# A change to a kernel

A Trainium2 kernel in raw Bass. Each change is traced through the code before it is run; then its result is given, and at the end why.

## The inputs

From the reference program:

~~~python
kernel_name = 'mk_macaron_d1_jaxref_r8_33ad34'
_drawn_inputs = setup_inputs
def setup_inputs(seed: int=0):
    np.random.seed(seed)
    _w = jnp.asarray
    def _L0_attn_setup():
        import jax, jax.numpy as jnp
        import numpy as np
        D_MODEL = 256
        NUM_HEADS = 16
        HEAD_DIM = D_MODEL // NUM_HEADS
        SCALE = HEAD_DIM ** (-0.5)
        ALPHA = 1.0
        key = jax.random.key(seed)
        ks = jax.random.split(key, 9)
        B, T = (2, 256)
        s = 0.02
        w = lambda k: jax.random.normal(k, (D_MODEL, D_MODEL), jnp.float32) * s
        b = lambda k: jax.random.normal(k, (D_MODEL,), jnp.float32) * s
        return {'x': jax.random.normal(ks[0], (B, T, D_MODEL), jnp.float32), 'q_w': w(ks[1]), 'q_b': b(ks[2]), 'k_w': w(ks[3]), 'k_b': b(ks[4]), 'v_w': w(ks[5]), 'v_b': b(ks[6]), 'o_w': w(ks[7]), 'o_b': b(ks[8])}
    _L0_attn_in = _L0_attn_setup()
    def _L0_ffn_setup():
        import jax, jax.numpy as jnp
        import numpy as np
        TOPK = 2
        NORM_TOPK = True
        SCALE = 1.0
        EPS = 1e-09
        key = jax.random.key(seed)
        ks = jax.random.split(key, 9)
        h, i, E = (256, 128, 16)
        std = 0.02
        return {'x': jax.random.normal(ks[0], (1, 256, h), jnp.float32), 'Wr': jax.random.normal(ks[1], (E, h), jnp.float32) * std, 'bias': jnp.zeros((E,), jnp.float32), 'Wg': jax.random.normal(ks[2], (E, h, i), jnp.float32) * std, 'Wu': jax.random.normal(ks[3], (E, h, i), jnp.float32) * std, 'Wd': jax.random.normal(ks[4], (E, i, h), jnp.float32) * std, 'sWg': jax.random.normal(ks[5], (h, i), jnp.float32) * std, 'sWu': jax.random.normal(ks[6], (h, i), jnp.float32) * std, 'sWd': jax.random.normal(ks[7], (i, h), jnp.float32) * std}
    _L0_ffn_in = _L0_ffn_setup()
    _d = {'L0_attn_x': _L0_attn_in['x'], 'L0_attn_q_w': _L0_attn_in['q_w'], 'L0_attn_q_b': _L0_attn_in['q_b'], 'L0_attn_k_w': _L0_attn_in['k_w'], 'L0_attn_k_b': _L0_attn_in['k_b'], 'L0_attn_v_w': _L0_attn_in['v_w'], 'L0_attn_v_b': _L0_attn_in['v_b'], 'L0_attn_o_w': _L0_attn_in['o_w'], 'L0_attn_o_b': _L0_attn_in['o_b'], 'L0_ffn_Wr': _L0_ffn_in['Wr'], 'L0_ffn_bias': _L0_ffn_in['bias'], 'L0_ffn_Wg': _L0_ffn_in['Wg'], 'L0_ffn_Wu': _L0_ffn_in['Wu'], 'L0_ffn_Wd': _L0_ffn_in['Wd'], 'L0_ffn_sWg': _L0_ffn_in['sWg'], 'L0_ffn_sWu': _L0_ffn_in['sWu'], 'L0_ffn_sWd': _L0_ffn_in['sWd']}
    _x0 = _d['L0_attn_x']
    _d['L0_attn_x'] = jax.random.normal(jax.random.fold_in(jax.random.key(seed), 1), (2, 512, 256), dtype=_x0.dtype)
    del _x0
    return _d
def setup_inputs(seed=0):
    import zlib
    import numpy as np
    out = dict(_drawn_inputs(seed))
    spreads = {'L0_ffn_bias': (0.0, 0.8)}
    factors = {'L0_attn_q_w': 8.0,
     'L0_attn_q_b': 64.0,
     'L0_attn_k_w': 8.0,
     'L0_attn_k_b': 22.548,
     'L0_attn_v_b': 8.0,
     'L0_attn_o_b': 2.954,
     'L0_ffn_Wr': 7.39,
     'L0_ffn_Wg': 6.784,
     'L0_ffn_Wu': 6.694,
     'L0_ffn_Wd': 6.69,
     'L0_ffn_sWg': 4.845,
     'L0_ffn_sWu': 4.753,
     'L0_ffn_sWd': 4.769}
    for name, (base, spread) in spreads.items():
        noise = np.random.default_rng([zlib.crc32(name.encode()), seed]).standard_normal(out[name].shape)
        drawn = base * np.exp(spread * noise) if base else spread * noise
        out[name] = jnp.asarray(drawn.astype(out[name].dtype))
    for name, factor in factors.items():
        out[name] = (out[name] * factor).astype(out[name].dtype)
    return out
~~~

## The kernel

This version passes the check below. Parts that the changes do not touch are left out, as marked.

~~~python
from contextlib import ExitStack
import concourse.bass as bass
from concourse import mybir
ALU = mybir.AluOpType
ACT = mybir.ActivationFunctionType
AX = mybir.AxisListType
F32 = mybir.dt.float32
F32R = mybir.dt.float32r
BF16 = mybir.dt.bfloat16
I32 = mybir.dt.int32
U32 = mybir.dt.uint32
P = 128
NEG = -3.0e38
def macaron_kernel(nc, x, q_w, k_w, v_w, o_w, qk_b, v_b, o_b, r_w, r_b, experts, masks, out):
    B, SEQ, D = x.shape
    E = experts.shape[0] - 1
    F = experts.shape[2] // 6
    N = B * SEQ
    NT = N // P
    KT = D // P
    NP_ = NT // 2
    H, HD = 16, 16
    QT = SEQ // P
    NB = (2 * N + E * (P - 1)) // P
    G = 4
    NG = B * H // G
    RING = 4
    XRING = 8
    PEEL = 5
    EPS_LN, EPS_TOP = 1e-5, 1e-9
    WE = KT * 2 * F + D
    GU = 2 * F
    XW = D + 1
    NOWHERE = 1 << 29
    STK = 6 * HD
    STM = STK + 2
    STD = STM + 6
    VW = HD + 1
    assert (P, KT, F, NB, QT) == (128, 2, 128, 31, 4)
    x_v = x.rearrange("b (t p) d -> p (b t) d", p=P)
    out_v = out.rearrange("b (t p) d -> p (b t) d", p=P)
    slots_x = nc.dram_tensor("slots_x", (NB * P, XW), F32, kind="Internal").ap()
    results = nc.dram_tensor("results", (2 * 2 * N, D), F32, kind="Internal").ap()
    parts_d = nc.dram_tensor("parts_d", (2, KT, B, 3, P, SEQ), BF16, kind="Internal").ap()
    with ExitStack() as ctx:
        def sb(name, shape, dt=F32, to=ctx):
            return to.enter_context(nc.sbuf_tensor(name, shape, dt))
        def sem(name):
            return ctx.enter_context(nc.semaphore(name))
        bank = [ctx.enter_context(nc.psum_tensor(f"bank{i}", [P, 512], F32)) for i in range(8)]
        wh = sb("wh", [P, E + 1, WE], F32R)
        r0 = ExitStack()
        w_raw = sb("w_raw", [P, E + 1, WE], F32, r0)
        r0.close()
        wl = sb("wl", [P, E + 1, WE], F32R)
        rw = [sb(f"rw_{i}", [P, KT, E], F32R) for i in "hl"]
        rw_s = sb("rw_s", [P, KT, E])
        res = sb("res", [P, NT, D])
        xn = sb("xn", [P, NT, XW])
        att = xn
        to_row = sb("to_row", [P, 4, NT], I32)
        ident = sb("ident", [P, P])
        ident_b = sb("ident_b", [P, P], BF16)
# ... lines 64 to 69 left out
        warm = sb("warm", [P, 8])
        eps = sb("eps", [P, 1])
        dec = sb("dec", [P, SEQ])
        hide = sb("hide", [P, P], BF16)
        rows_k = sb("rows_k", [6, SEQ], BF16)
        rows_q = sb("rows_q", [8, SEQ], BF16)
        qkb = sb("qkb", [P, 2, KT])
        vb = sb("vb", [P, D])
        ob = sb("ob", [P, D])
        rb = sb("rb", [P, E])
        dn = sb("dn", [P, E])
        kk = sb("kk", [P, NT])
        lt = sb("lt", [P, E, E], BF16)
        bno = sb("bno", [1, NB])
        mx = sb("mx", [P, NT])
        rsum = sb("rsum", [P, NT])
        top = sb("top", [P, 2, NT])
        fst = sb("fst", [P, NT])
        gate = sb("gate", [P, 2, NT])
        nblk = sb("nblk", [P, E])
        base = sb("base", [P, E])
        incl = sb("incl", [1, E])
        bex = sb("bex", [1, NB])
        bexi = sb("bexi", [1, NB + 1], I32)
        slot = sb("slot", [P, 2, NT], U32)
        r1 = ExitStack()
        xnT = [sb(f"xnT_{i}", [P, KT, N], F32R, r1) for i in "hl"]
        r1.close()
        r1 = ExitStack()
        sb("below_wa", [P, 2 * KT * N], F32, r1)
        r0 = ExitStack()
        wa_raw = [sb(f"wa_raw{j}", [P, KT, D], F32, r0) for j in "qkv"]
        r0.close()
        wa_l = [sb(f"wa{j}_l", [P, KT, D], F32R, r1) for j in "qkv"]
        wa = [[sb(f"wa{j}_h", [P, KT, D], F32R, r1), wa_l[j]] for j in range(3)]
        r1.close()
        ct = [sb(f"ct{i}", [P, 1280]) for i in range(6)]
        r2 = ExitStack()
        r0 = ExitStack()
        place_k = sb("place_k", [6, SEQ], F32, r0)
        place_q = sb("place_q", [8, SEQ], F32, r0)
        r0.close()
        yg = [sb(f"yg{i}", [P, 2, D], F32, r2) for i in range(4)]
        r0 = ExitStack()
        yg += [sb(f"yg{i}", [P, 2, D], F32, r0) for i in range(4, NT)]
        r0.close()
        xb = [sb(f"xb{i}", [P, XW], F32, r2) for i in range(4)]
        yi = [sb(f"yi{i}", [P, 1], U32, r2) for i in range(2 * RING)]
        xT = [[sb(f"xT{j}_{i}", [P, KT, P], F32R, r2) for i in "hl"] for j in range(2)]
        sg = [sb(f"sg{i}", [P, F], F32, r2) for i in range(2)]
        hm = [sb(f"hm{i}", [P, F], F32, r2) for i in range(2)]
        hT = [[sb(f"hT{j}_{i}", [P, P], F32R, r2) for i in "hl"] for j in range(2)]
        ysb = [sb(f"ysb{i}", [P, D], F32, r2) for i in range(RING)]
        zeros = sb("zeros", [P, XW], F32, r2)
        lgT = sb("lgT", [E, N], F32, r2)
        lg = sb("lg", [P, NT, E], F32, r2)
        pr = sb("pr", [P, NT, E], F32, r2)
        tmp = sb("tmp", [P, NT, E], F32, r2)
        oh = sb("oh", [P, 2, NT, E], F32, r2)
        ohs = sb("ohs", [P, NT, E], BF16, r2)
        big = sb("big", [P, NB * E], F32, r2)
        iota_i = sb("iota_i", [P, 512], I32, r2)
        r2.close()
        r3 = ExitStack()
        sb("below_xo", [P, 4 * G * SEQ], BF16, r3)
        xo = [sb(f"xo_{i}", [P, KT, SEQ], F32R, r3) for i in "hl"]
        r3.close()
        stk_k, stk_q = [], []
        for i in range(3):
            stk_k.append(sb(f"stk_k{i}", [STD, G, SEQ], BF16))
            stk_q.append(sb(f"stk_q{i}", [STD, G, SEQ], BF16))
        r4 = ExitStack()
        negm = [sb(f"negm{i}", [P, 2, G * QT], BF16, r4) for i in range(2)]
        mmax = [sb(f"mmax{i}", [P, G * QT], F32, r4) for i in range(2)]
        mT = [sb(f"mT{i}", [2 * G * QT, P], BF16, r4) for i in range(2)]
        rc = sb("rc", [P, QT, G], F32, r4)
        r3 = ExitStack()
        pq = [sb(f"pq{i}", [P, 512], F32, r3) for i in range(2)]
        part = [sb(f"part{j}", [P, 3, SEQ], BF16, r3) for j in range(3)]
        for t in (0, NT // 2):
            part.append(xn[:, t:t + 4, :].rearrange("p t d -> p (t d)")[:, 0:3 * SEQ // 2].bitcast(BF16)
                        .rearrange("p (i t) -> p i t", i=3))
        r3.close()
        r3 = ExitStack()
        osb = [sb(f"osb{i}", [P, 512], F32, r3) for i in range(2)]
        wo_h = sb("wo_h", [P, KT, D], F32R, r3)
        r0 = ExitStack()
        wo_raw = sb("wo_raw", [P, KT, D], F32, r0)
        r0.close()
        wo = [wo_h, sb("wo_l", [P, KT, D], F32R, r3)]
        r3.close()
        r4.close()
        sb("below_v", [P, 3584], F32)
        r5 = ExitStack()
        V = sb("V", [P, NT, H * VW + 16], F32, r5)
        r5.close()
        xb += [sb(f"xb{i}", [P, XW]) for i in range(4, XRING)]
        s_x = [sem(f"s_x{r}") for r in range(NP_)]
        s_small = sem("s_small")
        s_rws = sem("s_rws")
        s_const = sem("s_const")
        s_w = [sem(f"s_w{q}") for q in range(E + 1)]
        s_whi = sem("s_whi")
        s_wlo_v = sem("s_wlo_v")
        s_rw = sem("s_rw")
        s_zero = sem("s_zero")
        s_fill = sem("s_fill")
        s_dv = sem("s_dv")
        s_pool = sem("s_pool")
        s_mv = sem("s_mv")
        s_dev = sem("s_dev")
        s_xn = sem("s_xn")
        s_tr = sem("s_tr")
        s_thi = sem("s_thi")
        s_tlo = sem("s_tlo")
        s_rt = sem("s_rt")
        s_lt = sem("s_lt")
        s_lr = sem("s_lr")
        s_lg = sem("s_lg")
        s_ex = sem("s_ex")
        s_oh = sem("s_oh")
        s_cnt = sem("s_cnt")
        s_rk = sem("s_rk")
        s_slot = sem("s_slot")
        s_bex = sem("s_bex")
        s_sc = [sem(f"s_sc{i}") for i in range(4)]
        s_to = sem("s_to")
        s_xb = [sem(f"s_xb{i}") for i in range(XRING)]
        s_xt = sem("s_xt")
        s_xth = sem("s_xth")
# ... lines 200 to 253 left out
        EARLY = 8
        NJ = NT + NB
        t_tiles = [(0,), (3, 1), (2,)]
        ct_at = {0: 0, 3: 512, 1: 640, 2: 1024}
        LEAD = 6
# ... lines 259 to 261 left out
        NH = B * H
        def three(eng, to, xs, ws, ins):
            terms = [(k, a, b) for k in range(KT) for a, b in ((0, 0), (0, 1), (1, 0))] if ins is None else ins
            for i, (k, a, b) in enumerate(terms):
                mm = eng.matmul(to, xs(k, a), ws(k, b), start=i == 0, stop=i == len(terms) - 1)
            return mm
        turns = [(n, r) for n in (0, 1) for r in range(NT // 2)]
        turns += [(2, 0), (2, 1), (3, 0), (3, 1), (2, 2), (2, 3), (3, 2), (3, 3)]
        def number(n, r):
            return turns.index((n, r)) + 1
        def turn_bank(n, r):
            return bank[r % 2 + (2 if n == 3 and r < 2 else 0)]
        def turned(n, r, i):
            to, at = (xo, 2 * P * r) if n == 2 and r < 2 else (xnT, 2 * P * r)
            return to[i][:, :, at:at + 2 * P]
        def landed(f, b):
            r = b % XRING
            return s_xb[r], 16 * (f * ((NB - r + XRING - 1) // XRING) + b // XRING + 1)
        def over_blocks(step):
            for b in range(NB + 3):
                step(b, [0 <= b - k < NB for k in range(4)])
        block = ctx.enter_context(nc.Block())
        @block.sync
        def _(sp):
            def load_x(r):
                sp.dma_start(res[:, 2 * r:2 * r + 2, :], x_v[:, 2 * r:2 * r + 2, :]).then_inc(s_x[r], 16)
            def load_expert(q):
                sp.dma_start(w_raw[:, order[q], :], experts[order[q]]).then_inc(s_w[q], 16)
            for r in range(NP_):
                load_x(r)
            sp.dma_start(rw_s[:], r_w).then_inc(s_rws, 16)
            sp.dma_start(rb[:], r_b.partition_broadcast(P)).then_inc(s_small, 16)
            sp.dma_start(qkb[:], qk_b).then_inc(s_small, 16)
            sp.dma_start(vb[:], v_b.partition_broadcast(P)).then_inc(s_small, 16)
            sp.dma_start(ob[:], o_b.partition_broadcast(P)).then_inc(s_small, 16)
            load_expert(0)
            sp.wait_ge(s_zero, 3)
            sp.dma_start(slots_x.rearrange("(p a) d -> p a d", p=P),
                         zeros[:, None, :].to_broadcast([P, NB, XW])).then_inc(s_fill, 16)
            at = SEQ + 1 + P
            sp.wait_ge(s_place, 2)
            for to in (place_k[0:3, :], place_q[5:8, :]):
                sp.dma_start(to[0:2, :], masks[0:2, at:at + SEQ]).then_inc(s_msk, 16)
                sp.dma_start(to[2:3, :], masks[6:7, at:at + SEQ]).then_inc(s_msk, 16)
            for q in range(1, EARLY + 3):
                load_expert(q)
            for q, (gate_sem, count) in zip(range(EARLY + 3, E + 1, 2), ((s_to, 2), (s_sc[0], 8 * NT), (s_to, 3))):
                sp.wait_ge(gate_sem, count)
                load_expert(q)
                load_expert(q + 1)
            def blocks(f):
                def load(b):
                    sp.dma_start(xb[b % XRING][:], slots_x[b * P:(b + 1) * P, :]).then_inc(s_xb[b % XRING], 16)
                for i in range(4):
                    sp.wait_ge(s_sc[i], 16 * NT // 2 * (f + 1))
                for b in range(XRING):
                    load(b)
                if f == 0:
                    for j, w in enumerate((q_w, k_w, v_w)):
                        sp.dma_start(wa_raw[j][:], w).then_inc(s_was[j], 16)
                    sp.dma_start(dec[:], masks[:, 0:SEQ]).then_inc(s_dcy, 16)
                for b in range(XRING, NB):
# ... lines 324 to 326 left out
            def load_results(f):
                for r in range(RING):
                    sp.wait_ge(s_ys[r], 16 * ((NB - r + RING - 1) // RING) * (f + 1))
                rows_v = results.rearrange("(f k t p) d -> f t p k d", f=2, k=2, p=P)
                for t in range(NT):
                    sp.dma_start(yg[t][:], rows_v[f, t]).then_inc(s_yg[t], 16)
            def attention():
                def store_parts(it):
                    sp.wait_ge(s_pl, it + 1)
                    c, m, op = it // 4, it // 2 % 2, it % 2
                    sp.dma_start(parts_d[op, m, c].rearrange("i p t -> p i t"), part[it % 5][:])\
                        .then_inc(s_pd[it], 16)
                def load_stacks(g):
# ... lines 340 to 346 left out
                    for op, stk in ((1, stk_k), (0, stk_q)):
                        row = 0
                        for a, n in ((0, 3), (1, 2), (2, 1)):
                            src = parts_d[op, hg // 2, c].rearrange("i (d h) t -> d i h t", d=HD)
                            src = src[:, :, hg % 2 * G:(hg % 2 + 1) * G, :].rearrange("d i h t -> d i (h t)")
                            src = src[:, a:a + 1, :].to_broadcast([HD, n, G * SEQ]) if op else src[:, 0:n, :]
                            dst = stk[g % 3][row:row + n * HD, :, :].rearrange("p h t -> p (h t)")
                            sp.dma_start(dst, src).then_inc(s_stk[g % 3], 16)
                            row += n * HD
                def decay_rows(i):
                    for to, own in ((stk_k[i][STM:STD, :, :], rows_k), (stk_q[i][STK:STD, :, :], rows_q)):
                        n = own.shape[0]
                        sp.dma_start(to, own[:, None, :].to_broadcast([n, G, SEQ])).then_inc(s_dec, 16)
                def store_maxima(g):
                    sp.wait_ge(s_mts, g + 1)
                    dst = stk_k[g % 3][STK:STM, :, :].rearrange("a u (i t) -> a (u i) t", t=P)
                    sp.dma_start(dst, mT[g % 2][:]).then_inc(s_mr[g % 2], 16)
# ... lines 364 to 374 left out
                store_maxima(0)
                load_stacks(2)
                store_maxima(1)
                for g in range(3, NG):
                    load_stacks(g)
                    store_maxima(g - 1)
                store_maxima(NG - 1)
            blocks(0)
            load_results(0)
            attention()
            blocks(1)
            load_results(1)
            for t in range(NT):
                sp.wait_ge(s_cmb, NT + t + 1)
                sp.dma_start(out_v[:, t, :], res[:, t, :]).then_inc(s_out, 16)
            sp.wait_ge(s_out, 16 * NT)
        @block.gpsimd
        def _(pool):
            steps = [0]
            def link(ins):
                steps[0] += 1
                ins.then_inc(s_pool, 1)
                pool.wait_ge(s_pool, steps[0])
            pool.memset(eps[:], EPS_LN).then_inc(s_zero, 1)
            pool.memset(zeros[:, 0:D], 0.0).then_inc(s_zero, 1)
            pool.memset(zeros[:, D:XW].bitcast(I32), NOWHERE).then_inc(s_zero, 1)
            link(pool.memset(place_k[:], -1.0))
            link(pool.memset(place_q[:], 1.0))
            pool.affine_select(out=place_k[:], in_=place_k[:], compare_op=ALU.not_equal, fill=-1.0 * P, base=-5,
                               pattern=[[0, SEQ]], channel_multiplier=1).then_inc(s_place, 1)
            pool.affine_select(out=place_q[:], in_=place_q[:], compare_op=ALU.not_equal, fill=1.0 * P, base=-4,
                               pattern=[[0, SEQ]], channel_multiplier=1).then_inc(s_place, 1)
            link(pool.memset(ident[:], 0.0))
            pool.affine_select(out=ident[:], in_=ident[:], compare_op=ALU.not_equal, fill=1.0, base=0,
                               pattern=[[-1, P]], channel_multiplier=1).then_inc(s_const, 1)
            link(pool.iota(iota_i[:, 0:E], pattern=[[-1, E]], base=E, channel_multiplier=0))
            link(pool.tensor_copy(dn[:], iota_i[:, 0:E]))
            link(pool.iota(iota_i[:, 0:NT], pattern=[[P, NT]], base=0, channel_multiplier=0))
            link(pool.tensor_copy(kk[:], iota_i[:, 0:NT]))
            link(pool.iota(iota_i[0:1, 0:NB], pattern=[[P, NB]], base=0, channel_multiplier=0))
            link(pool.tensor_copy(bno[:], iota_i[0:1, 0:NB]))
            link(pool.memset(lt[:], float(P)))
            link(pool.affine_select(out=lt[:], in_=lt[:], compare_op=ALU.is_gt, fill=0.0, base=0,
                                    pattern=[[1, E], [-1, E]], channel_multiplier=0))
            link(pool.memset(ones_b[:], 1.0))
            link(pool.affine_select(out=below_b[:], in_=ones_b[:], compare_op=ALU.is_gt, fill=0.0, base=0,
                                    pattern=[[1, P]], channel_multiplier=-1))
            pool.tensor_copy(ident_b[:], ident[:]).then_inc(s_const, 1)
            link(pool.iota(to_row[:], pattern=[[P, 4 * NT]], base=0, channel_multiplier=1))
            link(pool.memset(hide[:], 0.0))
            pool.affine_select(out=hide[:], in_=hide[:], compare_op=ALU.is_ge, fill=NEG, base=0,
                               pattern=[[1, P]], channel_multiplier=-1).then_inc(s_hide, 1)
            def scatter(f):
                for k in range(2):
                    for half in range(2):
                        tiles = range(half * NT // 2, (half + 1) * NT // 2)
                        if k:
                            pool.wait_ge(s_sc[half], 16 * len(tiles) * (f + 1))
                        elif half == 0:
                            pool.wait_ge(s_xn, NP_ * (2 * f + 1))
                        pool.tensor_copy(xn[:, tiles[0]:tiles[-1] + 1, D].bitcast(I32),
                                         to_row[:, 2 * f + k, tiles[0]:tiles[-1] + 1]).then_inc(s_to, 1)
                        pool.wait_ge(s_to, 4 * f + 2 * k + half + 1)
                        pool.wait_ge(s_slot, 2 * f + k + 1)
                        if f == 0 and k == 0 and half == 0:
                            pool.wait_ge(s_fill, 16)
                        for t in tiles:
                            where = bass.IndirectOffsetOnAxis(ap=slot[:, k, t:t + 1], axis=0)
                            pool.indirect_dma_start(slots_x, where, xn[:, t, :], None)\
                                .then_inc(s_sc[2 * k + half], 16)
            def scatter_results(f):
                def step(b, live):
                    if live[0]:
                        pool.wait_ge(*landed(f, b))
                        pool.tensor_copy(yi[b % (2 * RING)][:], xb[b % XRING][:, D:XW].bitcast(U32)).then_inc(s_yi, 1)
                    if live[3]:
                        c = b - 3
                        pool.wait_ge(s_ye, f * NB + c + 1)
                        pool.wait_ge(s_yi, f * NB + c + 1)
                        where = bass.IndirectOffsetOnAxis(ap=yi[c % (2 * RING)][:], axis=0)
                        pool.indirect_dma_start(results, where, ysb[c % RING][:], None, bounds_check=4 * N - 1,
                                                oob_is_err=False).then_inc(s_ys[c % RING], 16)
                over_blocks(step)
            pool.wait_ge(s_small, 64)
            pool.tensor_scalar(qkb[:, 0, :], qkb[:, 0, :], HD ** -0.5, None, ALU.mult).then_inc(s_qkb, 1)
            scatter(0)
            scatter_results(0)
            pool.wait_ge(s_xt, NB)
            pool.memset(V[:], 1.0).then_inc(s_vone, 1)
            for it in range(8):
                pool.wait_ge(s_pm, it + 1)
                pool.tensor_tensor(part[it % 5][:, 2, :], pq[it % 2][:], part[it % 5][:, 1, :], ALU.subtract)\
                    .then_inc(s_pl, 1)
            for t in range(NT):
                pool.tensor_tensor(res[:, t, :], res[:, t, :], ob[:], ALU.add).then_inc(s_resb, 1)
            for it in range(3, 8):
                pool.wait_ge(s_pd[it], 16)
            raw = wo_raw[:]
            pool.dma_start(raw, o_w).then_inc(s_wos, 16)
            pool.wait_ge(s_wos, 16)
            link(pool.tensor_copy(wo[0][:], raw))
            pool.tensor_tensor(wo[1][:], raw, wo[0][:].bitcast(F32), ALU.subtract).then_inc(s_wo, 1)
            scatter(1)
            scatter_results(1)
        @block.scalar
        def _(act):
            loads = [0]
            def load_table(func):
                act.activation(warm[:, loads[0]:loads[0] + 1], eps[:], func)
                loads[0] += 1
            def split_high(q):
                act.wait_ge(s_w[q], 16)
                act.activation(wh[:, order[q], :], w_raw[:, order[q], :], ACT.Copy).then_inc(s_whi, 1)
            def deviation(n, r):
                act.wait_ge(s_mv, NP_ * n + r + 1)
                act.activation(dev[:, 2 * r:2 * r + 2], mv[:, 2 * r:2 * r + 2, 1], ACT.Sqrt, bias=eps[:])\
                    .then_inc(s_dev, 1)
            def turn_high(n, r):
                act.wait_ge(s_tr, number(n, r))
                src = turn_bank(n, r)[:].rearrange("p (k t) -> p k t", k=KT)
                act.activation(turned(n, r, 0), src, ACT.Copy).then_inc(s_thi, 1)
            def hidden(j, par, first):
                act.wait_ge(s_gu, j + 1)
                if not first:
                    act.wait_ge(s_hm, j - 1)
                act.activation(sg[par][:], bank[2 + par][:, 0:F], ACT.Silu).then_inc(s_sg, 1)
            def hidden_high(j, par, first):
                act.wait_ge(s_ht, j + 1)
                if not first:
                    act.wait_ge(s_y, j - 1)
                act.activation(hT[par][0][:], bank[4 + par][:, 0:P], ACT.Copy).then_inc(s_hth, 1)
            def logits_out(f, i):
                act.wait_ge(s_rt, 2 * f + i + 1)
                act.activation(lgT[:, i * 512:(i + 1) * 512], bank[4 + i][0:E, :], ACT.Copy).then_inc(s_lt, 1)
            def ffn(f):
# ... lines 510 to 522 left out
                        split_high(EARLY + i)
                if f == 0:
                    act.wait_ge(s_msk, 64)
                    act.activation(rows_k[:], place_k[:], ACT.Copy).then_inc(s_row, 1)
                    act.activation(rows_q[:], place_q[:], ACT.Copy).then_inc(s_row, 1)
                def step(b, live):
                    j = f * NJ + NT + b
                    if live[0]:
                        act.wait_ge(s_xt, f * NB + b + 1)
                        if b < 2:
                            act.wait_ge(s_gu, j - 1)
                        act.activation(xT[b % 2][0][:], bank[b % 2][:, 0:D].rearrange("p (k t) -> p k t", k=KT),
                                       ACT.Copy).then_inc(s_xth, 1)
                    if live[1]:
                        hidden(j - 1, (j - 1) % 2, False)
                    if live[2]:
                        hidden_high(j - 2, j % 2, False)
                over_blocks(step)
                if f == 0:
                    for j in range(3):
                        act.wait_ge(s_was[j], 16)
                        act.activation(wa[j][0][:], wa_raw[j][:], ACT.Copy, scale=1.0 if j else HD ** -0.5)\
                            .then_inc(s_wah, 1)
            act.wait_ge(s_zero, 2)
            load_table(ACT.Sqrt)
            for r in range(NP_ + 2):
                if r < NP_:
                    deviation(0, r)
                if r == 2:
                    act.wait_ge(s_rws, 16)
                    act.activation(rw[0][:], rw_s[:], ACT.Copy).then_inc(s_rw, 1)
                if r >= 2:
                    turn_high(0, r - 2)
            split_high(0)
            logits_out(0, 0)
            logits_out(0, 1)
            ffn(0)
            def part_high(it):
                m, op = it // 2 % 2, it % 2
                act.wait_ge(s_qk, it + 1)
                if it >= 5:
                    act.wait_ge(s_pd[it - 5], 16)
                act.activation(part[it % 5][:, 0, :], bank[2 + it % 2][:], ACT.Identity, bias=qkb[:, op, m:m + 1])\
                    .then_inc(s_ph, 1)
            load_table(ACT.Sqrt)
            act.wait_ge(s_qkb, 1)
            for r in range(3):
# ... lines 570 to 572 left out
            def part_middle(it):
                act.wait_ge(s_pr, it + 1)
                act.activation(part[it % 5][:, 1, :], pq[it % 2][:], ACT.Copy).then_inc(s_pm, 1)
# ... lines 576 to 592 left out
            def out_of_v(g):
                act.wait_ge(s_pv, g + 1)
                if g >= 2:
                    act.wait_ge(s_otr, g - 1)
                if g == 0:
                    for it in range(3, 8):
                        act.wait_ge(s_pd[it], 16)
                act.activation(osb[g % 2][:], bank[6][:], ACT.Copy).then_inc(s_ot, 1)
# ... lines 601 to 624 left out
        def _(pe):
            def turn(n, r):
                if r >= 2 and n < 2:
                    pe.wait_ge(s_tlo, number(n, r - 2))
                for k in range(KT):
                    for t in range(2):
                        mm = pe.transpose(turn_bank(n, r)[:, (2 * k + t) * P:(2 * k + t + 1) * P],
                                          xn[:, 2 * r + t, k * P:(k + 1) * P], ident[:])
                mm.then_inc(s_tr, 1)
            def rows(t):
                return lambda k, a: xnT[a][:, k, t * P:(t + 1) * P]
            def gate_up(j, par, first, xs, ws):
                if not first:
                    pe.wait_ge(s_hm, j - 1)
                three(pe, bank[2 + par][:, 0:GU], xs, ws, None).then_inc(s_gu, 1)
            def hidden_turn(j, par, first):
                pe.wait_ge(s_hm, j + 1)
                if not first:
                    pe.wait_ge(s_htl, j - 1)
                pe.transpose(bank[4 + par][:, 0:P], hm[par][:], ident[:]).then_inc(s_ht, 1)
            def down(j, par, wd):
                pe.wait_ge(s_htl, j + 1)
                three(pe, bank[6 + par][:, 0:D], lambda k, a: hT[par][a][:], lambda k, b: wd(b),
                      [(0, 0, 0), (0, 0, 1), (0, 1, 0)]).then_inc(s_y, 1)
            def logits(n, r):
                pe.wait_ge(s_tlo, number(n, r))
                mm = three(pe, bank[4 + r // 2][0:E, r % 2 * 2 * P:(r % 2 + 1) * 2 * P],
                           lambda k, a: rw[a][:, k, :],
                           lambda k, b: xnT[b][:, k, 2 * r * P:2 * (r + 1) * P], None)
                if r % 2:
                    mm.then_inc(s_rt, 1)
            def logits_turn(f, i):
                pe.wait_ge(s_lt, 2 * f + i + 1)
                for t in range(4 * i, 4 * i + 4):
                    mm = pe.transpose(bank[6][:, t * E:(t + 1) * E], lgT[:, t * P:(t + 1) * P], ident[0:E, 0:E])
                mm.then_inc(s_lr, 1)
            def ffn(f):
# ... lines 662 to 675 left out
                def w_s(k, b):
                    return (wh, wl)[b][:, E, k * GU:(k + 1) * GU]
                for i in range(NT + 2):
# ... lines 679 to 683 left out
                    if 0 <= i - 2 < NT:
                        if i - 2 >= 2:
                            pe.wait_ge(s_ysh, f * NT + i - 3)
                        down(j - 2, j % 2, lambda b: (wh, wl)[b][:, E, KT * GU:WE])
                pe.wait_ge(s_ysh, (f + 1) * NT)
                if f == 0:
# ... lines 690 to 693 left out
                def step(b, live):
# ... lines 695 to 700 left out
                    if live[0]:
                        pe.wait_ge(*landed(f, b))
                        if b < 2 and f:
                            pe.wait_ge(s_xtl, n - 1)
                        for k in range(KT):
                            mm = pe.transpose(bank[b % 2][:, k * P:(k + 1) * P],
                                              xb[b % XRING][:, k * P:(k + 1) * P], ident[:])
# ... lines 708 to 714 left out
                    if live[3]:
                        if f or b >= 5:
                            pe.wait_ge(s_ye, n - 4)
                        down(j - 3, (j - 3) % 2, lambda c: whl[c][:, bass.ds(at[b - 3] + KT * GU, D)])
                over_blocks(step)
            pe.wait_ge(s_const, 1)
# ... lines 721 to 730 left out
            def v_products(tiles):
                for t in tiles:
                    if t >= QT:
                        pe.wait_ge(s_v, t - QT + 1)
                    three(pe, bank[v_bank[t]][:, 0:D], rows(t), lambda k, b: wa[2][b][:, k, :], None)\
                        .then_inc(s_vp, 1)
            def qk_product(it):
                c, m, op = it // 4, it // 2 % 2, it % 2
                if it >= 2:
                    pe.wait_ge(s_pr, it - 1)
                three(pe, bank[2 + it % 2][:], lambda k, a: wa[op][a][:, k, m * P:(m + 1) * P],
                      lambda k, b: xnT[b][:, k, c * SEQ:(c + 1) * SEQ], None).then_inc(s_qk, 1)
            def score(n, i):
                g, u, num = n // G, n % G, QT * n + QT - 1 - i
                if n % G == 0 and i == QT - 1:
                    pe.wait_ge(s_stk[g % 3], 96 * (g // 3 + 1))
                if num >= 3:
                    pe.wait_ge(s_max, num - 2)
                pe.matmul(bank[s_bank[num % 3]][:, 0:(i + 1) * P], stk_k[g % 3][0:STK, u, i * P:(i + 1) * P],
                          stk_q[g % 3][0:STK, u, 0:(i + 1) * P], start=True, stop=True).then_inc(s_s, 1)
            def scores_t(n, i):
# ... lines 752 to 762 left out
                n_d = len(tiles)
                pe.matmul(to[:, 0:n_d * P], ident_b[:], hide[:, None, :].to_broadcast([P, n_d, P]), start=False,
                          stop=True, skip_group_check=True).then_inc(s_st, 1)
            def maxima_turn(g):
                pe.wait_ge(s_nm, g + 1)
                if g >= 3:
                    pe.wait_ge(s_att, g - 2)
                pe.transpose(bank[7][:].bitcast(BF16)[0:2 * G * QT, 0:P], negm[g % 2][:].rearrange("p a n -> p (a n)"),
                             ident_b[:]).then_inc(s_mt, 1)
# ... lines 772 to 786 left out
            def out_turn(g):
                pe.wait_ge(s_ot, g + 1)
                pe.wait_ge(s_mts, min(g + 3, NG))
                if g >= 1:
                    pe.wait_ge(s_att, g)
                for i in range(QT):
                    mm = pe.transpose(bank[7][:, i * P:(i + 1) * P], osb[g % 2][:, i * P:(i + 1) * P], ident[:])
                mm.then_inc(s_otr, 1)
# ... lines 795 to 817 left out
            def project(t):
                if t >= 2:
                    pe.wait_ge(s_res2, t - 1)
                own = (lambda k, a: xo[a][:, k, t * P:(t + 1) * P]) if t < QT else rows(t)
                three(pe, bank[o_bank[t // QT][t % 2]][:, 0:D], own, lambda k, b: wo[b][:, k, :], None)\
                    .then_inc(s_o, 1)
            for n in range(G - LEAD, NH + G):
# ... lines 825 to 876 left out
        def _(dve):
            steps = [0]
            def link(ins):
                steps[0] += 1
                ins.then_inc(s_dv, 1)
                dve.wait_ge(s_dv, steps[0])
            def split_low(q):
                e = order[q]
                dve.wait_ge(s_whi, q + 1)
                dve.tensor_tensor(wl[:, e, :], w_raw[:, e, :], wh[:, e, :].bitcast(F32), ALU.subtract)\
                    .then_inc(s_wlo_v, 1)
            def statistics(r):
                for t in (2 * r, 2 * r + 1):
                    ins = dve.bn_stats(stats[:, t, :], res[:, t, :])
                link(ins)
                for t in (2 * r, 2 * r + 1):
                    ins = dve.bn_aggr(mv[:, t, :], stats[:, t, :])
                ins.then_inc(s_mv, 1)
            def normal_rows(n, r):
                dve.wait_ge(s_dev, NP_ * n + r + 1)
                link(dve.reciprocal(rstd[:, 2 * r:2 * r + 2], dev[:, 2 * r:2 * r + 2]))
                for t in (2 * r, 2 * r + 1):
                    ins = dve.tensor_scalar(xn[:, t, 0:D], res[:, t, :], mv[:, t, 0:1], rstd[:, t:t + 1],
                                            ALU.subtract, ALU.mult)
                ins.then_inc(s_xn, 1)
            def turn_low(n, r):
                dve.wait_ge(s_thi, number(n, r))
                src = turn_bank(n, r)[:].rearrange("p (k t) -> p k t", k=KT)
                dve.tensor_tensor(turned(n, r, 1), src, turned(n, r, 0).bitcast(F32), ALU.subtract).then_inc(s_tlo, 1)
            def over_e(a):
                return a.unsqueeze(2).to_broadcast([P, NT, E])
            def over_t(a):
                return a[:, None, :].to_broadcast([P, NT, E])
            def route(f):
                dve.wait_ge(s_lr, 2 * f + 2)
                if f == 0:
                    dve.wait_ge(s_const, 2)
                    dve.wait_ge(s_small, 64)
                tt, red = dve.tensor_tensor, dve.tensor_reduce
                link(tt(lg[:], bank[6][:, 0:NT * E].rearrange("p (t e) -> p t e", e=E), over_t(rb[:]), ALU.add))
                link(red(mx[:], lg[:], AX.X, ALU.max))
                tt(lg[:], lg[:], over_e(mx[:]), ALU.subtract).then_inc(s_lg, 1)
                dve.wait_ge(s_ex, f + 1)
                for k in range(2):
                    src = pr
                    if k:
                        link(dve.scalar_tensor_tensor(out=lg[:].rearrange("p t e -> p (t e)"),
                                                      in0=oh[:, 0].rearrange("p t e -> p (t e)"), scalar=-4.0,
                                                      in1=pr[:].rearrange("p t e -> p (t e)"), op0=ALU.mult,
                                                      op1=ALU.add))
                        src = lg
                    link(red(top[:, k, :], src[:], AX.X, ALU.max))
                    link(tt(tmp[:], src[:], over_e(top[:, k, :]), ALU.is_equal))
                    link(tt(tmp[:], tmp[:], over_t(dn[:]), ALU.mult))
                    link(red(fst[:], tmp[:], AX.X, ALU.max))
                    link(tt(oh[:, k], over_t(dn[:]), over_e(fst[:]), ALU.is_equal))
                tt(ohs[:], oh[:, 0], oh[:, 1], ALU.add).then_inc(s_oh, 1)
                link(red(mx[:], pr[:], AX.X, ALU.add))
                link(dve.reciprocal(rsum[:], mx[:]))
                dve.wait_ge(s_cnt, f + 1)
                cnt = big[:, 0:E * NT].rearrange("p (e k) -> p e k", k=NT)
                link(tt(cnt, bank[4][:, 0:E].unsqueeze(2).to_broadcast([P, E, NT]),
                        kk[:, None, :].to_broadcast([P, E, NT]), ALU.is_gt))
                link(red(nblk[:], cnt, AX.X, ALU.add))
                before = big[:, 0:E * E].rearrange("p (e g) -> p e g", g=E)
                link(tt(before, nblk[:, None, :].to_broadcast([P, E, E]), lt[:], ALU.mult))
                link(red(base[:], before, AX.X, ALU.add))
                dve.wait_ge(s_rk, f + 1)
# ... lines 945 to 950 left out
                ends = big[0:1, 0:NB * (E - 1)].rearrange("p (b e) -> p b e", e=E - 1)
                link(tt(ends, incl[:, None, 0:E - 1].to_broadcast([1, NB, E - 1]),
                        bno[:].unsqueeze(2).to_broadcast([1, NB, E - 1]), ALU.is_le))
                with nc.allow_low_precision(reason="sums of whole numbers, exact in float32"):
                    link(red(bex[:], ends, AX.X, ALU.add))
                dve.tensor_scalar(bexi[:, 0:NB], bex[:], float(WE), None, ALU.mult).then_inc(s_bex, 1)
                link(tt(top[:], top[:], rsum[:, None, :].to_broadcast([P, 2, NT]), ALU.mult))
                link(tt(fst[:], top[:, 0, :], top[:, 1, :], ALU.add))
                link(dve.tensor_scalar(fst[:], fst[:], EPS_TOP, None, ALU.add))
                link(dve.reciprocal(rsum[:], fst[:]))
                link(dve.scalar_tensor_tensor(out=gate[:], in0=top[:], scalar=0.5,
                                              in1=rsum[:, None, :].to_broadcast([P, 2, NT]),
                                              op0=ALU.mult, op1=ALU.mult))
            def times_up(j, par, first):
                dve.wait_ge(s_sg, j + 1)
                if not first:
                    dve.wait_ge(s_ht, j - 1)
                dve.tensor_tensor(hm[par][:], sg[par][:], bank[2 + par][:, F:GU], ALU.mult).then_inc(s_hm, 1)
            def hidden_low(j, par):
                dve.wait_ge(s_hth, j + 1)
                dve.tensor_tensor(hT[par][1][:], bank[4 + par][:, 0:P], hT[par][0][:].bitcast(F32), ALU.subtract)\
                    .then_inc(s_htl, 1)
            def ffn(f):
# ... lines 974 to 987 left out
                def step(b, live):
                    j = f * NJ + NT + b
                    if live[0]:
                        dve.wait_ge(s_xth, f * NB + b + 1)
                        dve.tensor_tensor(xT[b % 2][1][:], bank[b % 2][:, 0:D].rearrange("p (k t) -> p k t", k=KT),
                                          xT[b % 2][0][:].bitcast(F32), ALU.subtract).then_inc(s_xtl, 1)
                    if live[1]:
# ... lines 995 to 1003 left out
                over_blocks(step)
                dve.wait_ge(s_ysh, NT * (f + 1))
                if f == 0:
                    for j in range(3):
                        dve.wait_ge(s_wah, j + 1)
                        dve.scalar_tensor_tensor(out=wa[j][1][:], in0=wa_raw[j][:], scalar=1.0 if j else HD ** -0.5,
                                                 in1=wa[j][0][:].bitcast(F32), op0=ALU.mult, op1=ALU.subtract)\
                            .then_inc(s_wap, 1)
            def combine(f, r, ks=(0, 1)):
                for k in ks:
                    for t in (2 * r, 2 * r + 1):
                        if k == 0:
                            dve.wait_ge(s_yg[t], 16 * (f + 1))
                        else:
                            dve.wait_ge(s_cm0, NT * f + t + 1)
                        dve.scalar_tensor_tensor(out=res[:, t, :], in0=yg[t][:, k, :],
                                                 scalar=gate[:, k, t:t + 1], in1=res[:, t, :], op0=ALU.mult,
                                                 op1=ALU.add).then_inc((s_cm0, s_cmb)[k], 1)
            def loaded(r):
                dve.wait_ge(s_x[r], 16)
            def router_low():
                dve.wait_ge(s_rw, 1)
                dve.tensor_tensor(rw[1][:], rw_s[:], rw[0][:].bitcast(F32), ALU.subtract).then_inc(s_rw, 1)
            for r in range(NP_ + 2):
                if r < NP_:
                    loaded(r)
                    statistics(r)
                if 1 <= r <= NP_:
                    normal_rows(0, r - 1)
                if r == NP_:
                    router_low()
                if r >= 2:
                    turn_low(0, r - 2)
            split_low(0)
            ffn(0)
            def part_rest(it):
                m, op = it // 2 % 2, it % 2
                dve.wait_ge(s_ph, it + 1)
                if it >= 2:
                    dve.wait_ge(s_pl, it - 1)
                dve.scalar_tensor_tensor(out=pq[it % 2][:], in0=bank[2 + it % 2][:], scalar=qkb[:, op, m:m + 1],
                                         in1=part[it % 5][:, 0, :], op0=ALU.add, op1=ALU.subtract)\
                    .then_inc(s_pr, 1)
            def v_rows(tiles):
                for t in tiles:
                    dve.wait_ge(s_vp, t + 1)
                    to = V[:, t, 0:H * VW].rearrange("p (h w) -> p h w", w=VW)[:, :, 0:HD]
                    dve.tensor_tensor(to, bank[v_bank[t]][:, 0:D].rearrange("p (h w) -> p h w", w=HD),
                                      vb[:].rearrange("p (h w) -> p h w", w=HD), ALU.add).then_inc(s_v, 1)
# ... lines 1053 to 1080 left out
            def maximum(n, i):
                g, num = n // G, QT * n + QT - 1 - i
                dve.wait_ge(s_s, num + 1)
                w = (i + 1) * P
                s_i = bank[s_bank[num % 3]][:, 0:w]
                dve.tensor_tensor_reduce(s_i, s_i, dec[:, SEQ - w:SEQ], 1.0, NEG,
                                         ALU.add, ALU.max, mmax[g % 2][:, n % G * QT + i:n % G * QT + i + 1])\
                    .then_inc(s_max, 1)
            def negated(g):
                if g >= 2:
                    dve.wait_ge(s_mt, g - 1)
                dve.wait_ge(s_max, QT * G * (g + 1))
                link(dve.tensor_scalar(negm[g % 2][:, 0, :], mmax[g % 2][:], -1.0, None, ALU.mult))
                dve.scalar_tensor_tensor(out=negm[g % 2][:, 1, :], in0=mmax[g % 2][:], scalar=-1.0,
                                         in1=negm[g % 2][:, 0, :], op0=ALU.mult, op1=ALU.subtract)\
                    .then_inc(s_nm, 1)
            def normalise(g):
                c, hg = g // 4, g % 4
                if g == 0:
                    dve.wait_ge(s_pd[3], 16)
                    dve.wait_ge(s_pd[4], 16)
                dve.wait_ge(s_otr, g + 1)
                src = bank[7][:].rearrange("p (i u w) -> p i u w", i=QT, w=32)
                link(dve.reciprocal(rc[:], src[:, :, :, HD]))
                to = att[:, c * QT:(c + 1) * QT, hg * G * HD:(hg + 1) * G * HD].rearrange("p i (u w) -> p i u w", w=HD)
                dve.tensor_tensor(to, src[:, :, :, 0:HD], rc[:].unsqueeze(3).to_broadcast([P, QT, G, HD]), ALU.mult)\
                    .then_inc(s_att, 1)
            def maxima_out(n):
                if n % G == 0 and G <= n <= NH:
                    g = n // G - 1
                    dve.wait_ge(s_mt, g + 1)
                    if g >= 2:
                        dve.wait_ge(s_mr[g % 2], 16 * (g // 2))
                    dve.tensor_copy(mT[g % 2][:], bank[7][:].bitcast(BF16)[0:2 * G * QT, 0:P]).then_inc(s_mts, 1)
# ... lines 1115 to 1124 left out
            def projected(r):
                for t in (2 * r, 2 * r + 1):
                    dve.wait_ge(s_o, t + 1)
                    dve.tensor_tensor(res[:, t, :], bank[o_bank[t // QT][t % 2]][:, 0:D], res[:, t, :], ALU.add)\
                        .then_inc(s_res2, 1)
                dve.wait_ge(s_res2, 2 * r + 2)
# ... lines 1131 to 1166 left out
_INS = ["x", "q_w", "k_w", "v_w", "o_w", "qk_b", "v_b", "o_b", "r_w", "r_b", "experts", "masks"]
def _by_partition(a):
    return a.reshape(-1, P, a.shape[1]).transpose(1, 0, 2)
def _masks():
    import numpy as np
    p, c = np.arange(P)[:, None], np.arange(512)[None]
    behind = np.where(c - 384 <= p, c - 384.0 - p, NEG)
    diagonal = np.where(p <= c[:, :P], p - 1.0 * c[:, :P], NEG)
    rows = np.zeros((P, 512))
    tile = c[0] // P
    rows[0] = -(c[0] % P + 1)
    rows[1] = -P * np.maximum(tile - 1, 0)
    rows[2] = -P * (tile == 3)
    rows[3:6], rows[6], rows[7] = 1, tile == 0, tile == 1
    return np.concatenate([behind, p - 127.0, diagonal, rows], axis=1).astype(np.float32)
def _heads_inside(a):
    b = a.reshape(a.shape[:-1] + (-1, 8, 16))
    return b.swapaxes(-1, -2).reshape(a.shape)
def kernel(**inputs):
# ... lines 1186 to 1188 left out
    a = {name.removeprefix("L0_"): np.asarray(v) for name, v in inputs.items()}
    given = {"x": a["attn_x"], "v_b": a["attn_v_b"], "o_b": a["attn_o_b"], "r_b": a["ffn_bias"]}
    for i in "qkvo":
        given[f"{i}_w"] = _by_partition(a[f"attn_{i}_w"].T)
    given["q_w"], given["k_w"] = (_heads_inside(given[f"{i}_w"]) for i in "qk")
    given["r_w"] = _by_partition(a["ffn_Wr"].T)
    given["qk_b"] = np.stack([_heads_inside(a[f"attn_{i}_b"]).reshape(-1, P) for i in "qk"]).transpose(2, 0, 1)
    g, u, d = (np.concatenate([a[f"ffn_W{i}"], a[f"ffn_sW{i}"][None]]) for i in "gud")
    n = len(g)
    gu = np.stack([w.reshape(n, -1, P, w.shape[2]) for w in (g, u)], axis=3)
# ... lines 1199 to 1203 left out
    for name in _INS:
        arrays[f"in_{name}"] = v = np.ascontiguousarray(given[name])
        args.append(nc.dram_tensor(f"in_{name}", v.shape, mybir.dt.from_np(v.dtype), kind="ExternalInput").ap())
    args.append(nc.dram_tensor("out", given["x"].shape, F32, kind="ExternalOutput").ap())
# ... lines 1208 to 1211 left out
~~~

## The check

Each version is built for the chip and then run in the instruction-level simulator with its race detector on. The run must end, and the outputs must be finite and agree with the reference within bounds. A version can fail by a data race, a semaphore race, a deadlock, NaN or inf, wrong values, a read of memory that it has not written, or a refusal by the build. The simulator fills memory that was never written with NaN and refuses most reads of bytes that still belong to an earlier tile.

## Change 1, to the kernel above

~~~diff
--- before.py
+++ after.py
@@ -103,6 +103,10 @@
         wa_l = [sb(f"wa{j}_l", [P, KT, D], F32R, r1) for j in "qkv"]
         wa = [[sb(f"wa{j}_h", [P, KT, D], F32R, r1), wa_l[j]] for j in range(3)]
         r1.close()
+        r6 = ExitStack()
+        sb("below_zeros", [P, 2 * KT * N], F32, r6)
+        zeros = sb("zeros", [P, 11, XW], F32, r6)
+        r6.close()
         ct = [sb(f"ct{i}", [P, 1280]) for i in range(6)]
         r2 = ExitStack()
         r0 = ExitStack()
@@ -120,7 +124,6 @@
         hm = [sb(f"hm{i}", [P, F], F32, r2) for i in range(2)]
         hT = [[sb(f"hT{j}_{i}", [P, P], F32R, r2) for i in "hl"] for j in range(2)]
         ysb = [sb(f"ysb{i}", [P, D], F32, r2) for i in range(RING)]
-        zeros = sb("zeros", [P, XW], F32, r2)
         lgT = sb("lgT", [E, N], F32, r2)
         lg = sb("lg", [P, NT, E], F32, r2)
         pr = sb("pr", [P, NT, E], F32, r2)
@@ -173,6 +176,8 @@
         s_wlo_v = sem("s_wlo_v")
         s_rw = sem("s_rw")
         s_zero = sem("s_zero")
+        s_eps = sem("s_eps")
+        s_rb = sem("s_rb")
         s_fill = sem("s_fill")
         s_dv = sem("s_dv")
         s_pool = sem("s_pool")
@@ -290,14 +295,15 @@
             for r in range(NP_):
                 load_x(r)
             sp.dma_start(rw_s[:], r_w).then_inc(s_rws, 16)
-            sp.dma_start(rb[:], r_b.partition_broadcast(P)).then_inc(s_small, 16)
+            sp.dma_start(rb[:], r_b.partition_broadcast(P)).then_inc(s_rb, 16)
+            load_expert(0)
+            rows_of = slots_x.rearrange("(p a) d -> p a d", p=P)
+            sp.wait_ge(s_zero, 2)
+            for a, n in ((0, 11), (11, 10), (21, 10)):
+                sp.dma_start(rows_of[:, a:a + n, :], zeros[:, 0:n, :]).then_inc(s_fill, 16)
             sp.dma_start(qkb[:], qk_b).then_inc(s_small, 16)
             sp.dma_start(vb[:], v_b.partition_broadcast(P)).then_inc(s_small, 16)
             sp.dma_start(ob[:], o_b.partition_broadcast(P)).then_inc(s_small, 16)
-            load_expert(0)
-            sp.wait_ge(s_zero, 3)
-            sp.dma_start(slots_x.rearrange("(p a) d -> p a d", p=P),
-                         zeros[:, None, :].to_broadcast([P, NB, XW])).then_inc(s_fill, 16)
             at = SEQ + 1 + P
             sp.wait_ge(s_place, 2)
             for to in (place_k[0:3, :], place_q[5:8, :]):
@@ -395,9 +401,7 @@
                 steps[0] += 1
                 ins.then_inc(s_pool, 1)
                 pool.wait_ge(s_pool, steps[0])
-            pool.memset(eps[:], EPS_LN).then_inc(s_zero, 1)
-            pool.memset(zeros[:, 0:D], 0.0).then_inc(s_zero, 1)
-            pool.memset(zeros[:, D:XW].bitcast(I32), NOWHERE).then_inc(s_zero, 1)
+            pool.memset(eps[:], EPS_LN).then_inc(s_eps, 1)
             link(pool.memset(place_k[:], -1.0))
             link(pool.memset(place_q[:], 1.0))
             pool.affine_select(out=place_k[:], in_=place_k[:], compare_op=ALU.not_equal, fill=-1.0 * P, base=-5,
@@ -437,7 +441,7 @@
                         pool.wait_ge(s_to, 4 * f + 2 * k + half + 1)
                         pool.wait_ge(s_slot, 2 * f + k + 1)
                         if f == 0 and k == 0 and half == 0:
-                            pool.wait_ge(s_fill, 16)
+                            pool.wait_ge(s_fill, 48)
                         for t in tiles:
                             where = bass.IndirectOffsetOnAxis(ap=slot[:, k, t:t + 1], axis=0)
                             pool.indirect_dma_start(slots_x, where, xn[:, t, :], None)\
@@ -455,9 +459,9 @@
                         pool.indirect_dma_start(results, where, ysb[c % RING][:], None, bounds_check=4 * N - 1,
                                                 oob_is_err=False).then_inc(s_ys[c % RING], 16)
                 over_blocks(step)
-            pool.wait_ge(s_small, 64)
+            scatter(0)
+            pool.wait_ge(s_small, 48)
             pool.tensor_scalar(qkb[:, 0, :], qkb[:, 0, :], HD ** -0.5, None, ALU.mult).then_inc(s_qkb, 1)
-            scatter(0)
             scatter_results(0)
             pool.wait_ge(s_xt, NB)
             pool.memset(V[:], 1.0).then_inc(s_vone, 1)
@@ -543,7 +547,7 @@
                         act.wait_ge(s_was[j], 16)
                         act.activation(wa[j][0][:], wa_raw[j][:], ACT.Copy, scale=1.0 if j else HD ** -0.5)\
                             .then_inc(s_wah, 1)
-            act.wait_ge(s_zero, 2)
+            act.wait_ge(s_eps, 1)
             load_table(ACT.Sqrt)
             for r in range(NP_ + 2):
                 if r < NP_:
@@ -911,7 +915,7 @@
                 dve.wait_ge(s_lr, 2 * f + 2)
                 if f == 0:
                     dve.wait_ge(s_const, 2)
-                    dve.wait_ge(s_small, 64)
+                    dve.wait_ge(s_rb, 16)
                 tt, red = dve.tensor_tensor, dve.tensor_reduce
                 link(tt(lg[:], bank[6][:, 0:NT * E].rearrange("p (t e) -> p t e", e=E), over_t(rb[:]), ALU.add))
                 link(red(mx[:], lg[:], AX.X, ALU.max))
@@ -1024,6 +1028,8 @@
             def router_low():
                 dve.wait_ge(s_rw, 1)
                 dve.tensor_tensor(rw[1][:], rw_s[:], rw[0][:].bitcast(F32), ALU.subtract).then_inc(s_rw, 1)
+            dve.memset(zeros[:, :, 0:D], 0.0).then_inc(s_zero, 1)
+            dve.memset(zeros[:, :, D:XW].bitcast(I32), NOWHERE).then_inc(s_zero, 1)
             for r in range(NP_ + 2):
                 if r < NP_:
                     loaded(r)
~~~

### Trace

1. Hunks in order.
   - Allocation: `zeros` becomes `[P, 11, XW]` in a new stack `r6`, above a `below_zeros` spacer. The old `[P, XW]` tile leaves `r2`, so `lgT`, `lg`, `pr`, `tmp`, `oh`, `ohs`, `big` and `iota_i` move down.
   - Semaphores: `s_eps` and `s_rb` are added.
   - Sync queue: `rb` signals `s_rb`; `load_expert(0)` and the fill move before the `qkb`, `vb` and `ob` loads. The fill is three DMAs gated by `s_zero` 2.
   - Pool: both memsets of `zeros` go; `eps` signals `s_eps`.
   - Scatter: `s_fill` 16 becomes 48.
   - Pool: `scatter(0)` precedes the `s_small` wait, now 48.
   - Scalar: the wait becomes `s_eps` 1.
   - Vector, `route`: `s_small` 64 becomes `s_rb` 16.
   - Vector start: two memsets of `zeros`.

2. Where does the new `zeros` lie? Call the address after `slot` base. `xnT` is 2 tiles of KT*N*4 = 8192 bytes, so base to base+16384. `below_zeros` has 2*2*1024 floats = 16384 bytes, so `zeros` starts just past `xnT` and takes 11*257*4 = 11308 bytes, to base+27692. After `r6.close()`, `ct` begins at base again: 6*5120 = 30720 bytes. The top of the allocation does not rise, and `zeros` stays below the end of `ct`. Space closes.

3. Which tiles share base+16384 to base+27692? They are `wa_raw` and `wa_l` (16384 to 22528), the high `wa` tiles (22528 to 28672), and `ct3` to `ct5`. Can `wa_raw` be loaded while the fill still reads `zeros`? In `blocks(0)` the sync queue first runs `sp.wait_ge(s_sc[i], 16 * NT // 2 * (f + 1))`, 64 for each i. Those increments come from scatters issued after `pool.wait_ge(s_fill, 48)`. All three fills have therefore landed before `wa_raw` is written. The `wa` splits wait on those loads, and `ct` serves attention, later still. The early writers, ACT and DVE into `xnT`, stop at base+16384.

4. Does the fill cover `slots_x`? `rows_of` is `[128, 31, 257]`; pairs (0,11), (11,10), (21,10) cover rows 0–10, 11–20 and 21–30. Sources are `zeros[:, 0:11]`, then `0:10` twice, inside the 11 rows. Each DMA adds 16, so `s_fill` ends at 48 and the wait asks for the full total. The Trainium skill's DMA page warns that a shared count can be filled early by a later DMA; at the full sum of all three no partial completion is possible.

5. Who writes `zeros` before it is read? `dve.memset(zeros[:, :, 0:D], 0.0)` and `dve.memset(zeros[:, :, D:XW].bitcast(I32), NOWHERE)` cover columns 0–255 and 256 of all 11 rows. The bytes are disjoint, so the two need no wait between them. Each increments `s_zero`, and `sp.wait_ge(s_zero, 2)` needs both. NOWHERE is 2^29, a power of two, exact even through an fp32 path. The destination is SBUF, legal for VectorE.

6. The waits removed on `s_zero`. ACT previously waited for 2, relying on Pool memsets; it reads `eps` in `load_table` and `deviation`. `pool.memset(eps[:], EPS_LN).then_inc(s_eps, 1)` and `act.wait_ge(s_eps, 1)` supply that now, before any read.

7. The vector queue lost its wait for all of `s_small`. It reads `rb`, `vb` and `qkb`. `rb` is read in `route(0)` after `s_rb` 16, whose only printed increment is the `rb` DMA. `vb` is read in `v_rows`, which itself waits only on `s_vp`. Is the `vb` load ordered before it? Pool waits `s_small` 48 (three loads, 3*16 = 48) before `scatter_results(0)`. The result scatters signal `s_ys`; `load_results(0)` waits on every `s_ys[r]` before loading `yg`, and `combine` waits `s_yg[t]` before updating `res`. The normalised rows behind the V products derive from that `res`, so the chain s_small, s_ys, s_yg, DVE exists even though the call site of `combine(0, …)` is left out. `V` itself also needs Pool's memset, signalled by `s_vone`, issued later than the `s_small` wait.

8. `qkb` and `ob`. `part_rest` reads `qkb` after `s_ph`; ACT's `part_high` comes after `act.wait_ge(s_qkb, 1)`, and `s_qkb` follows Pool's `s_small` 48. `ob` is read only by Pool, after the same wait. Both are ordered.

9. Could the reordering make a cycle? Sync waits for `s_zero` 2, which DVE supplies with its first two instructions, without waits. Next is `s_place` 2, near the start of Pool. Pool's `scatter(0)` needs `s_xn`, `s_slot` and `s_fill`: DVE's route needs `s_lr`, `s_const`, `s_rb`, `s_ex`, `s_cnt` and `s_rk`, none dependent on `s_qkb`. ACT waits for `s_qkb` only after `ffn(0)`, and Pool reaches it straight after `scatter(0)`. The three small loads are issued before the gated expert loads. A left-out wait for `s_small` 64 would hang, but none is printed.

10. The moved `r2` tiles. Offsets are from the end of `ct`: yg 8192, xb 4112, yi at least 32, xT 4096, sg and hm 2048, hT 2048, ysb 4096 give at least 24624. `lgT` now starts no lower than there, and lower than before. `xo` ends at 16384+8192 = 24576, and the stacks end at 6*4096 = 24576. Does `lgT` hit either? No, it clears by 48 bytes or more.

11. `lgT` does newly reach into the range of `negm`, `mmax`, `mT` and `rc` (24576 to 25408). First pass: PE's `logits_turn` reads of `lgT` precede `s_lr`, on which DVE waited before attention writes these tiles. Second pass: ACT writes `lgT` after `s_rt`, which PE raises after `s_tlo` of the n=3 turns, behind all attention work of PE and DVE on these tiles. `mT` is also read by `store_maxima`; its landing is needed by the transposed scores, whose waits in `scores_t` are left out, but `stk_k` rows STK:STM depend on them.

12. The other moved tiles: `lg` to `big` overlap `osb`, `wo_h` and `wo_l`. In `route(1)` they are written after `s_lr`, behind PE's `project` matmuls, which the TensorE page of the Trainium skill says complete in program order. `iota_i` is used only at the start, far ahead of `part`. `V` starts at 38912, beyond everything in `r2`.

13. Weighing: no printed access is left unordered. The riskiest is `vb` in `v_rows` after the loss of `dve.wait_ge(s_small, 64)`; it is closed by `pool.wait_ge(s_small, 48)` ahead of `scatter_results(0)` together with `dve.wait_ge(s_yg[t], 16 * (f + 1))`. The remaining doubt is a left-out use of `s_small` or of the overlaid bytes. The forecast is a pass.

Verdict before the run: it passes the check (chance of passing: 86 in 100).

### Result

The version passed the check.

## Why change 1 passed

A near version failed with a data race:

~~~text
RaceCondition: Single-core race (core 0)
WRITE(xnT_h) without proper synchronization with prior op READ(zeros) that updates None to 16, but this WRITE only waited on None >= 0. The prior op is SDMA packets on HWDGE queue of SP (qSPDynamicHW) engines 0,1,2,3,4,5,6,7,8,9,10,11,12,13,14,15 (#7 on engine 0).
Prior Instruction I-60 :  SP DMACopy wait:S[s_zero]>=2 out=[dt.float32@slots_x_set:[[7967, 128], [1, 4112]]] in=[dt.float32@zeros_set:[[4112, 128], [1, 4112]]] queue=qSPDynamicHW mode=Copy oob_is_err=True cce_op=AluOpType.bypass single_packet=False ant_dge_precooked=True  update:S[s_fill]+=16
[cut]
~~~

From that version to this one:

~~~diff
--- before.py
+++ after.py
@@ -105,5 +105,6 @@
         r1.close()
         r6 = ExitStack()
-        zeros = sb("zeros", [P, 16, XW], F32, r6)
+        sb("below_zeros", [P, 2 * KT * N], F32, r6)
+        zeros = sb("zeros", [P, 11, XW], F32, r6)
         r6.close()
         ct = [sb(f"ct{i}", [P, 1280]) for i in range(6)]
@@ -299,6 +300,6 @@
             rows_of = slots_x.rearrange("(p a) d -> p a d", p=P)
             sp.wait_ge(s_zero, 2)
-            sp.dma_start(rows_of[:, 0:16, :], zeros[:]).then_inc(s_fill, 16)
-            sp.dma_start(rows_of[:, 16:NB, :], zeros[:, 0:NB - 16, :]).then_inc(s_fill, 16)
+            for a, n in ((0, 11), (11, 10), (21, 10)):
+                sp.dma_start(rows_of[:, a:a + n, :], zeros[:, 0:n, :]).then_inc(s_fill, 16)
             sp.dma_start(qkb[:], qk_b).then_inc(s_small, 16)
             sp.dma_start(vb[:], v_b.partition_broadcast(P)).then_inc(s_small, 16)
@@ -441,5 +442,5 @@
                         pool.wait_ge(s_slot, 2 * f + k + 1)
                         if f == 0 and k == 0 and half == 0:
-                            pool.wait_ge(s_fill, 32)
+                            pool.wait_ge(s_fill, 48)
                         for t in tiles:
                             where = bass.IndirectOffsetOnAxis(ap=slot[:, k, t:t + 1], axis=0)
~~~

The place that could most easily have broken is the address of `zeros`. The three fill DMAs, issued from the sync queue, may still be reading it while ACT and DVE turn rows into `xnT` through `turn_high(0, …)` and `turn_low(0, …)`, and no wait on `s_fill` stands in front of those writes. Pool alone waits for it, in `scatter`.

The line that keeps it right is `sb("below_zeros", [P, 2 * KT * N], F32, r6)`. The two `xnT` tiles take 2 × 2 × 1024 × 4 = 16384 bytes per partition; the spacer takes 2 × 2 × 1024 × 4 = 16384 too, so `zeros` begins where `xnT_l` ends. Eleven rows end at 16384 + 11308 = 27692, under the 30720 bytes of `ct`.

The near version put `zeros` at the start of the same region. Its message names `WRITE(xnT_h)` against `READ(zeros)` by a DMA that updates `s_fill`, with 4112 elements a partition, which is 16 × 257. The write "only waited on None >= 0", so nothing orders it. The rule, from the message and the code: when tiles share bytes after a stack closes, a sync-queue DMA's read of one needs a wait, direct or through a chain, before an engine writes the same bytes through the other. The later tenants of the new place, `wa_raw` and those after it, stand behind `s_sc`, whose scatters follow `pool.wait_ge(s_fill, 48)`.

On a chip. No chip run of this version is shown, and a pass in the simulator leaves that open.

The trace in hindsight. The forecast was right. Steps 2 and 3 decided it: the spacer equals `xnT`, and the `wa_raw` loads follow `s_sc`, hence `s_fill` 48. Most of its counts hold. Step 3, "`wa_raw` and `wa_l` (16384 to 22528)": `wa_raw` and the three `wa_l` share the region after `r0.close()`, and each set is 3 × 2048 = 6144 bytes, so that range is right; its "`ct3` to `ct5`" is right too, since `ct3` runs from 15360 to 20480 and is the first to overlap. Step 10, "the stacks end at 6*4096 = 24576", recounts right. Step 12's list of overlaps is short: `lg` to `big` also share bytes with the second `pq` tile (up to 29504), with the first two `part` tiles (29504 to 35648) and with `wo_raw` (31552 to 33600), which the step does not weigh. Step 7 rested on left-out lines for where `combine(0, …)` is called, step 11 on those of `scores_t`; the pass settles both for the simulator, and the doubt over an unseen `s_small` 64.

To carry over. When a buffer is moved into a region that other tiles reuse, add up its byte range against each tile there, and for each overlap find the wait that holds the other tile's first write until the last DMA read has landed.
